# A change to a kernel

A Trainium2 kernel in raw Bass. Each change is traced through the code before it is run; then its result is given, and at the end why.

## The inputs

The reference program's inputs, by name, type and shape:

~~~text
L0_attn_x: float32 [2, 1024, 128]
L0_attn_W_Q: float32 [128, 128]
L0_attn_W_KV: float32 [128, 256]
L0_attn_W1: float32 [128, 128]
L0_attn_b1: float32 [128]
L0_attn_W2: float32 [128, 128]
L0_attn_b2: float32 [128]
L0_ffn_n1_w: float32 [128]
L0_ffn_n2_w: float32 [128]
L0_ffn_wq: float32 [128, 128]
L0_ffn_wk: float32 [128, 128]
L0_ffn_wv: float32 [128, 128]
L0_ffn_wo: float32 [128, 128]
L0_ffn_qn_w: float32 [8]
L0_ffn_kn_w: float32 [8]
L0_ffn_gate_w: float32 [4, 128]
L0_ffn_e0_up: float32 [256, 128]
L0_ffn_e0_down: float32 [128, 256]
L0_ffn_e1_w1: float32 [256, 128]
L0_ffn_e1_w2: float32 [256, 128]
L0_ffn_e1_down: float32 [128, 256]
L0_ffn_e2_l1: float32 [256, 128]
L0_ffn_e2_l2: float32 [256, 256]
L0_ffn_e2_l3: float32 [256, 256]
L0_ffn_e2_l4: float32 [128, 256]
L0_ffn_e3_down: float32 [128, 128]
L0_ffn_e3_up: float32 [256, 128]
L0_ffn_e3_out: float32 [128, 256]
L1_attn_W_K: float32 [16, 64, 128]
L1_attn_W_Q: float32 [16, 64, 128]
L1_attn_W_V: float32 [16, 64, 128]
L1_attn_W_O: float32 [128, 1024]
L1_ffn_Wg: float32 [128, 8]
L1_ffn_W11: float32 [8, 128, 256]
L1_ffn_W12: float32 [8, 128, 256]
L1_ffn_W2: float32 [8, 256, 128]
~~~

## The kernel

This version passes the check below. Parts that the changes do not touch are left out, as marked.

~~~python
from contextlib import ExitStack
import numpy as np
import concourse.bass as bass
from concourse import mybir
F32 = mybir.dt.float32
F32R = mybir.dt.float32r
I32 = mybir.dt.int32
U32 = mybir.dt.uint32
ALU = mybir.AluOpType
ACT = mybir.ActivationFunctionType
AX = mybir.AxisListType
P = 128
B, S, D = 2, 1024, 128
NT = B * S // P
TB = S // P
# ... lines 16 to 20 left out
CS = 64
# ... lines 22 to 29 left out
E0, E1, HID = 4, 8, 256
TILES1 = 40
SLOTS = TILES1 * P
assert TILES1 * P >= 2 * B * S + E1 * (P - 1)
# ... lines 34 to 39 left out
W1_PARTS = [("wq", H1 * HD1), ("wk", H1 * HD1), ("wv", H1 * HD1), ("wo", H1 * HD1), ("gate", E1),
            ("w11", E1 * HID), ("w12", E1 * HID), ("w2", E1 * HID)]
# ... lines 42 to 56 left out
def program(nc, x_in, w0_in, w1_in, out):
    with ExitStack() as ctx:
        def sb(name, shape, dt=F32):
            return ctx.enter_context(nc.sbuf_tensor(name, shape, dt))
# ... lines 61 to 65 left out
        X = sb("X", [P, NT, D])
        XT = sb("XT", [P, B * S + CS])
        ident = sb("ident", [P, P])
        lr_mask = sb("lr_mask", [P, P])
        lr_mask_h = sb("lr_mask_h", [P, P])
        ones = sb("ones", [P, P])
        zero = sb("zero", [P, HG])
        eps = sb("eps", [P, 2])
        stats = sb("stats", [P, NT, 6])
        mv = sb("mv", [P, NT, 2])
        sd = sb("sd", [P, NT])
        rstd = sb("rstd", [P, NT])
        ssq = sb("ssq", [P, NT])
        rms_sd = sb("rms_sd", [P, NT])
        rms_r = sb("rms_r", [P, NT])
        pe_ = sb("pe_", [P, 4, 2, 512])
        HI = pe_[:, :, :, :].rearrange("p h m n -> p (h m n)").rearrange("p (t n) -> p t n", t=NT)
        ZT = pe_[:, 2:4, :, :]
        QZ, SZ = (pe_[:, 2 * a:2 * a + 2, :, :].rearrange("p h m n -> p (h m) n") for a in range(2))
        ots = sb("ots", [P, 2, 512])
        NMH0 = sb("NMH0", [P, HG, 4, 2])
        rz = sb("rz", [P, 2, 16])
        hss, hsd = ots[:, 0, :], ots[:, 1, :]
        wqkv_n = sb("wqkv_n", [P, 3 * D])
        lg = sb("lg", [P, NT, 8])
        lgm = sb("lgm", [P, NT, 8], I32)
        lgx = sb("lgx", [P, NT])
        ge = sb("ge", [P, NT, 8])
        gp = sb("gp", [P, NT, 8])
        gc = ots[:, :, :].rearrange("p a n -> p (a n)").rearrange("p (f n) -> p f n", f=8)
        rank = sb("rank", [P, NT, 8])
        wt0 = sb("wt0", [P, E0, NT])
        wt1 = sb("wt1", [P, E1, NT])
        wsum = sb("wsum", [P, NT])
        with nc.sbuf_tensor("qta", [P, HG, S], F32R) as qta, nc.sbuf_tensor("qtb", [P, HG, S], F32R) as qtb:
            pass
        W1 = sb("W1", [P, W1_N])
        assert W1_N >= 2 * HG * S + 512
        mask_row0 = W1[:, 2 * HG * S:2 * HG * S + 512]
        with ExitStack() as early:
            def sb0(name, shape, dt=F32):
                return early.enter_context(nc.sbuf_tensor(name, shape, dt))
            xc = sb0("xc", [P, 2, CS])
            kvs = sb0("kvs", [P, 2, 4, P])
            kv = kvs[:, 0, :, :]
            vb = sb0("vb", [P, 2, P])
            g1 = sb0("g1", [P, P])
            g2 = sb0("g2", [P, P])
            g3 = sb0("g3", [P, P])
            zb = sb0("zb", [P, 2, P])
            zh = sb0("zh", [P, 2, P])
            th = sb0("th", [P, 2, P])
            sl = sb0("sl", [P, 2, P])
            du = sb0("du", [P, P])
            dd = sb0("dd", [P, P])
            grc = sb0("grc", [P, 8, P])
            gr = grc[:, 0:6, :].rearrange("p (m a) n -> p m a n", m=2)
            STN = 3 * P + 2 * P + 2
            st = sb0("st", [P, STN])
# ... lines 125 to 137 left out
            tmqs = sb0("tmqs", [P, 2, TB, P])
# ... lines 139 to 146 left out
        tmk = area(TB * P).rearrange("p (t n) -> p t n", t=TB)
        tmv = area(TB * P).rearrange("p (t n) -> p t n", t=TB)
# ... lines 149 to 158 left out
        VS = sb("VS", [P, B, TB, P])
# ... lines 160 to 165 left out
        NM = sb("NM", [P, 2 * TB])
        SM = sb("SM", [P, 2, 2 * TB])
        RS = sb("RS", [P, 2 * TB])
# ... lines 169 to 172 left out
        sel = lr_mask_h[:, :].rearrange("p (t e) -> p t e", e=8)
# ... lines 174 to 193 left out
        dve_chain, act_chain, pool_chain = sem("dve_chain"), sem("act_chain"), sem("pool_chain")
# ... lines 195 to 265 left out
        def merge(turns, **streams):
            left = {name: list(items) for name, items in streams.items()}
            order = [left[name].pop(0) for name in turns]
            assert not any(left.values())
# ... lines 270 to 279 left out
        def vector_steps(items):
            vec = []
            for r in items:
                if r[0] == "tk":
                    vec.append(("ka", r[1]))
                elif r[0] == "a":
                    vec.append(("mx", r[1]))
                    c, h, i, k = PIECES0[r[1]]
                    if (c, i, k) == (1, TB - 1, 1):
# ... lines 289 to 365 left out
        m0_dve = Steps(sem("m0_vector"), dve0)
        def unit_freed(u):
            then = units[u][3]
            return (m0_act, ("u", u)) if then == "gelu" else (m0_dve, ("sg", u) if then == "silu" else ("tm", u))
        def two(name):
            return sem(name + "_0"), sem(name + "_1")
        ROUNDS = B * H1 // 2
        TURNS = [(u, k) for u in range(2 * TB) for k in range((u // 2 + 4) // 4)]
        GROUPS = [range(0, 4), range(4, 6), range(6, 8)]
        GROUP_OF = {i: g for g, tiles_ in enumerate(GROUPS) for i in tiles_}
        PAIRS = range(0, TB, 2)
        S_BANK = [u % 4 if u < 8 else 2 * (u % 2) for u in range(2 * TB)]
        S_AFTER = {0: (14,), 1: (14,), 2: (15,), 3: (15,), 8: (4, 5), 9: (6, 7)}
        S_AFTER.update({u: (u - 4,) for u in range(4, 8)})
        S_AFTER.update({u: (u - 2,) for u in range(10, 16)})
        Z_BANK = 6
        RING = (4, 5, 7)
        def steps1(text):
            steps = []
            for word in text.split():
                name = word.rstrip("'+")
                kind = name.rstrip("0123456789.")
                late = word.count("'") - word.count("+")
                steps.append(((kind,) + tuple(int(n) for n in name[len(kind):].split(".")), late))
            return steps
        PE1 = steps1("S0 T14.1' md0' S1 q1+ T13.1' S2 mt0 S3 T15.0' k0+ T14.0' q0+ S4 T15.1' mu1 T1.0 S5 T0.0 pv2' "
                     "T2.0 S6 T3.0 mu0 S7 k1+ gate0+ T5.0 S8 T4.0 T6.0 v1+ S9 mu2 S10 w6' T7.0 w4' S11 T8.0 T8.1 pv0 "
                     "T9.1 T9.0 T10.1 S12 gate1 T10.0 mu3 T11.0 S13 v0+ w0 w2 T11.1 S14 T13.0 S15 T12.1 T12.0 pv1")
        DVE1 = steps1("mx13' x0' tc11.1' x2' mx14' mx15' cm0' ql1 zc1' cm1' mx0 mx1 qr1+ kd1 mx2 gate1 kr0+ mx3 tc15.1' "
                     "cm2' mh1 mx5 tc0.0 mx4 tc1.0 ql0+ zc2' cm3' cm4' cm5' mx6 mh0 mx7 mx8 tc6.0 kd0+ gate0+ mx9 mh2 "
                     "x6' cm7' mx10 x4' cm6' mx11 tc9.1 tc9.0 mx12 gate2 mh3")
        ACT1 = steps1("ex14' tc12.1' tc14.1' ex15' my0' tc13.1' mc0 tc15.0' ex0 gate0 tc14.0' ex1 qr0+ mg1 ex2 ex3 ex4 "
                     "ex5 tc3.0 tc2.0 mg0 ex6 kr1+ tc5.0 ex7 tc4.0 ex8 vc1+ mg2 ex9 tc7.0 tc8.1 tc8.0 ex10 ex11 tc10.1 "
# ... lines 399 to 405 stand in the diff
        def rounds(steps):
            for slot in range(-1, ROUNDS + 1):
                for item, late in steps:
                    r = slot - late
                    if item[0] == "gate":
                        if r == 0:
                            yield item, r
                    elif item[0] == "send":
                        if (item, r) in SENDS:
                            yield item, r
                    elif item[0] == "cm":
                        if r == ROUNDS - 1:
                            yield item, r
                    elif item[0] in MOE:
                        if 0 <= r - MOE_FROM < BATCHES:
                            yield item, r
                    elif 0 <= r < ROUNDS:
                        yield item, r
        scored, turned, weighed, added, staged1 = (
            sem("l1_scores"), sem("l1_turned"), sem("l1_pv"), sem("l1_out_products"), sem("l1_qkv_products"))
        score_max, low_q, dup_k, out_added = (
            sem("l1_max"), sem("l1_q_low"), sem("l1_k_doubled"), sem("l1_out_added"))
        score_exp = sem("l1_exp")
        turned_a, turned_v, z_a, z_v, raw_a, raw_v, val_a, val_v = (
            sem("l1_turned_by_act"), sem("l1_turned_by_dve"), sem("l1_z_by_act"), sem("l1_z_by_dve"),
# ... lines 431 to 434 left out
        chosen, routed = sem("l1_experts_chosen"), sem("l1_tokens_placed")
# ... lines 436 to 441 left out
        combined = two("m1_combined")
# ... lines 443 to 463 left out
        counts(DVE1, mx=score_max, ql=low_q, kd=dup_k, x=out_added, tc=turned_v, zc=z_v, qr=raw_v, kr=raw_v, vc=val_v,
# ... lines 465 to 471 left out
        for item, r in rounds(PE1):
# ... lines 473 to 477 left out
        def after(e, item, r):
            if r >= (MOE_FROM if item[0] in MOE else 0):
                s, n = done1[item, r]
                e.wait_ge(s, n)
# ... lines 482 to 484 left out
        def after_all(e, items, r):
# ... lines 486 to 489 left out
            for n, s in last.values():
# ... lines 491 to 500 left out
        def prob_rows(u, r):
            return PN[:, (2 * TB * r + u) % NPROB, 0:(u // 2 + 1) * P]
# ... lines 503 to 550 left out
        def of_batch(b):
            return slice(b * TB, (b + 1) * TB)
        def head_half(v, b):
            return v[:, b * TB * 32:(b + 1) * TB * 32]
        def head_factors(b):
            def heads_of(lo, hi):
                return QKV[:, of_batch(b), lo:hi].rearrange("p t (h e) -> p t h e", e=HD0)
            inverse = head_half(hss, b).rearrange("p (t h) -> p t h", t=TB).unsqueeze(3).broadcast_to([P, TB, 32, HD0])
            weights = [w0(n).unsqueeze(1).unsqueeze(1).broadcast_to([P, TB, H0, HD0]) for n in ("qn", "kn")]
# ... lines 560 to 566 left out
        def _(sp):
            xs = x_in.rearrange("(t p) d -> p t d", p=P)
            sp.dma_start(X[:, 0:TB, :], xs[:, 0:TB, :]).then_inc(x_loaded, 16)
            sp.dma_start(X[:, TB:NT, :], xs[:, TB:NT, :]).then_inc(x_loaded, 16)
            sp.dma_start(W0[:, :], w0_in).then_inc(w0_loaded, 16)
            sp.wait_ge(s0_dve.sem, s0_dve.at(("zt", 1), TRIPS - 1))
            sp.wait_ge(s0_pe.sem, s0_pe.at(("to", 1), TRIPS - 1))
            for lo, hi in ((0, W1_AT["wv"][1]), W1_AT["gate"]):
                sp.dma_start(W1[:, lo:hi], w1_in[:, lo:hi]).then_inc(w1_loaded, 16)
            sp.wait_ge(wo_zero, 1)
            for lo in range(0, TILES1, H1):
                n = min(H1, TILES1 - lo)
                sp.dma_start(by_expert[lo * P:(lo + n) * P, :].rearrange("(j p) d -> p j d", p=P), WOZ[:, 0:n, :])\
                    .then_inc(slots_cleared, 16)
            sp.wait_ge(slots_cleared, 48)
            pairs = WOZ[:, :, :].rearrange("p (m h) n -> p h m n", h=2)
            lo, hi = W1_AT["wo"]
            for h in range(2):
                rows = slice(h * HD1, (h + 1) * HD1)
                sp.dma_start(pairs[rows, h, :, :], w1_in[rows, lo:hi].rearrange("p (m n) -> p m n", n=D))\
                    .then_inc(wo_loaded, 16)
            lo = W1_AT["w11"][0]
            experts_in = w1_in[:, lo:lo + 3 * E1 * HID].rearrange("p (a n) -> p a n", a=3)
            sp.wait_ge(routed, 1)
            for n in range(BATCHES):
                r = MOE_FROM + n
                after(sp, ("md", 0), r - 2)
                for j in range(4):
                    at = sp.value_load(offs[0:1, 4 * n + j:4 * n + j + 1], min_val=0, max_val=(E1 - 1) * HID)
                    sp.dma_start(WST[:, 4 * (n % 2) + j, :].rearrange("p (a n) -> p a n", a=3),
                                 experts_in[:, :, bass.ds(at, HID)]).then_inc(weights_in[n % 2], 16)
                if n == 0:
                    for k in range(2):
                        sp.wait_ge(dispatched[k], 16 * NT)
                after(sp, ("mt", 0), r - 2)
                sp.dma_start(XGS[:, n % 2, :, :], by_expert[4 * n * P:4 * (n + 1) * P, :].rearrange("(c p) d -> p c d", p=P))\
                    .then_inc(tokens_in[n % 2], 16)
                if n:
                    after(sp, ("my", 0), r - 1)
                    sp.dma_start(expert_out[4 * (n - 1) * P:4 * n * P, :].rearrange("(c p) d -> p c d", p=P),
                                 YS[:, :].rearrange("p (c d) -> p c d", c=4)).then_inc(y_stored, 16)
            after(sp, ("my", 0), MOE_FROM + BATCHES - 1)
            sp.dma_start(expert_out[4 * (BATCHES - 1) * P:SLOTS, :].rearrange("(c p) d -> p c d", p=P),
                         YS[:, :].rearrange("p (c d) -> p c d", c=4)).then_inc(y_stored, 16)
            for b in range(B):
                sp.wait_ge(combined[b], TB)
                sp.dma_start(out[b * S:(b + 1) * S, :].rearrange("(t p) d -> p t d", p=P), X[:, b * TB:(b + 1) * TB, :])                    .then_inc(stored, 16)
            sp.wait_ge(stored, 32)
        @block.gpsimd
        def _(pool):
            count = [0]
            def link(ins):
                count[0] += 1
                ins.then_inc(pool_chain, 1)
                pool.wait_ge(pool_chain, count[0])
            pool.sem_inc(t_pool.sem, t_pool.per_trip)
            link(pool.memset(ident[:, :], 0.0))
            link(pool.affine_select(out=ident[:, :], in_=ident[:, :], compare_op=ALU.not_equal, fill=1.0, base=0,
                                    pattern=[[-1, P]], channel_multiplier=1))
            link(pool.memset(mask_row0, 0.0))
            last = mask_row0[:, 512 - P:512]
            link(pool.affine_select(out=last, in_=last, compare_op=ALU.is_ge, fill=MASKED, base=0,
                                    pattern=[[-1, P]], channel_multiplier=1))
            for m, v in ((lr_mask, -LR), (lr_mask_h, -LR / 2)):
                link(pool.memset(m[:, :], v))
                for half in range(2):
                    rows = m[half * CS:(half + 1) * CS, :].rearrange("p (b s) -> p b s", b=2)
                    link(pool.affine_select(out=rows, in_=rows, compare_op=ALU.is_ge, fill=0.0, base=-1,
                                            pattern=[[0, 2], [1, CS]], channel_multiplier=-1))
            link(pool.memset(ones[:, :], 1.0))
            link(pool.memset(zero[:, :], 0.0))
            link(pool.memset(eps[:, 0:1], LN_EPS))
            link(pool.memset(eps[:, 1:2], RMS_EPS))
            link(pool.memset(okay[:, :], 1.0))
            for tm, at in ((tmk, QM), (tmv, HD0)):
                link(pool.memset(tm, 0.0))
                link(pool.memset(tm.rearrange("p t (h n) -> p t h n", h=HG)[:, :, :, at:at + 1], 1.0))
            pool.memset(tmqs[:, :, :, :], 0.0).then_inc(const_ready, 1)
            pool.wait_ge(const_ready, N_CONST)
            for stack in (qta, qtb):
                ins = pool.tensor_copy(stack[:, :, :], zero[:, :].unsqueeze(2).broadcast_to([P, HG, S]))
            ins.then_inc(a0_zero, 1)
            def ttt(run):
                with pool.Fori(0, CHUNKS) as c:
                    pool.wait_ge(run.mm, c * run.tm + 1)
# ... lines 652 to 659 left out
            def heads(ap, b, g, off):
                v = ap[:, b * TB:(b + 1) * TB, bass.ds(g * (HG * HD0) + off, HG * HD0)]
# ... lines 662 to 683 left out
            def values(trip, b, g):
                wait(pool, s0_pe, ("pv", NB - 1), trip, 1)
                pool.tensor_copy(put(tmv, 0), heads(QKV, b, g, 2 * D)).then_inc(s0_values, 1)
            def diagonals(trip, some):
                for n in some:
                    wait(pool, s0_act, ("ex", n, HG - 1), trip)
                    block = pe_[:, :, n % 2, 0:P]
                    pool.affine_select(out=block, in_=block, compare_op=ALU.is_ge, fill=0.0, base=0,
                                       pattern=[[0, HG], [1, P]], channel_multiplier=-1).then_inc(s0_masked, 1)
            def slot(s, before, b, g, more):
                values(before, b, g)
# ... lines 695 to 720 left out
            values(TRIPS - 1, 1, TRIPS // 2 - 1)
# ... lines 722 to 734 left out
            link(pool.affine_select(out=last, in_=last, compare_op=ALU.is_ge, fill=MASKED, base=0,
                                    pattern=[[-1, P]], channel_multiplier=1))
            link(pool.memset(lower[:, :], 1.0))
            link(pool.affine_select(out=lower[:, :], in_=lower[:, :], compare_op=ALU.is_ge, fill=0.0, base=-1,
# ... lines 739 to 753 left out
            for item, r in rounds(POOL1):
# ... lines 755 to 774 left out
                elif kind == "kl":
                    after(pool, ("kh", c), r)
                    for h in range(2):
                        rows = head_rows(h)
                        ins = pool.tensor_tensor(KB[rows, b, h, cols], RAW[rows, 1, cols],
                                                 KA[rows, b, h, cols].bitcast(F32), ALU.subtract)
# ... lines 781 to 787 left out
            for t in range(NT):
                for k in range(2):
                    if t:
                        pool.wait_ge(fetched[k], 16 * t)
                    pool.indirect_dma_start(YG[t // TB][:, 2 * (t % TB) + k, :], None, expert_out[:, :],
# ... lines 793 to 795 left out
        def _(act):
# ... lines 797 to 818 left out
            def square(b):
                act.wait_ge(qkv_done, TB * (b + 1))
# ... lines 821 to 825 left out
            evict(range(TB))
            square(0)
            evict(range(TB, TB + 4))
            root(0)
            evict(range(TB + 4, NT))
# ... lines 831 to 846 left out
            def slot(order, s, before):
                for r in order:
# ... lines 849 to 858 left out
                    elif r[0] == "copy":
                        _, kind, half, h = r
                        dst = qta if kind == "tq" else qtb
                        rows = slice(32 * h, 32 * h + 32)
                        wait(act, f0_pe, (kind, half), s)
                        act.copy(dst[rows, h, 512 * half:512 * (half + 1)], PS[rows, TURN_BANK, :])\
# ... lines 865 to 918 left out
            for item, r in rounds(ACT1):
                kind = item[0]
                if kind == "ex":
                    u = item[1]
                    after(act, ("mx", u), r)
                    before = (u - NPROB) % (2 * TB)
# ... lines 925 to 956 left out
                elif kind == "gate":
                    gate(1, E1)
# ... lines 959 to 977 left out
        def _(dve):
            count = [0]
            def link(ins):
                count[0] += 1
                ins.then_inc(dve_chain, 1)
                dve.wait_ge(dve_chain, count[0])
# ... lines 984 to 987 left out
            def norm(layer):
                for t in range(NT):
                    if layer == 0:
                        dve.wait_ge(x_loaded, 32)
                    ins = dve.bn_stats(stats[:, t, :], X[:, t, :])
# ... lines 993 to 998 left out
                for t in range(NT):
                    dve.tensor_scalar(to[:, t, :], X[:, t, :], mv[:, t, 0:1], rstd[:, t:t + 1], ALU.subtract,
# ... lines 1001 to 1020 left out
            def head_sums(b):
                dve.wait_ge(hsq, b + 1)
                dve.tensor_reduce(head_half(hss, b).rearrange("p (t h) -> p t h", t=TB),
                                  LO[:, of_batch(b), :].rearrange("p t (h e) -> p t h e", e=HD0), AX.X, ALU.add)\
# ... lines 1025 to 1174 left out
            def check_maxima():
                return dve.tensor_reduce(cmax[:, :], grc[:, 4:8, :], AX.X, ALU.max, apply_absolute_value=True)
            def check_bounds():
                return dve.scalar_tensor_tensor(cin[:, :], cmax[:, 0:2], CONVERGED, cmax[:, 2:4], ALU.mult, ALU.is_ge)
# ... lines 1179 to 1187 left out
            def slot(order, s, before, b, g):
                kta_, tmq = kta[:, b, :], tmqs[:, b, :, :]
                for r in order:
# ... lines 1191 to 1196 left out
                    elif r[0] == "a":
# ... lines 1198 to 1209 left out
                        else:
                            dve.tensor_reduce(dst, piece, AX.X, ALU.max, negate=True).then_inc(f0_dve.sem, 1)
                        if (c, i, k) == (1, TB - 1, 1):
# ... lines 1213 to 1218 left out
                    elif r[0] == "to":
# ... lines 1220 to 1224 left out
                        dst = Z0[:, (1 - b) * TB + 4 * c:(1 - b) * TB + 4 * c + 4, bass.ds(g * (HG * HD0), HG * HD0)]
                        dve.tensor_tensor(dst.rearrange("p t (h e) -> p t h e", h=HG),
                                          ov[:, :, 0:HD0].rearrange("p (i h) n -> p i h n", i=4),
                                          rz[:, c, :].rearrange("p (i h) -> p i h", i=4).unsqueeze(3)
                                          .broadcast_to([P, 4, HG, HD0]), ALU.mult).then_inc(s0_dve.sem, 1)
# ... lines 1230 to 1243 left out
            link(dve.tensor_scalar(finite, finite, 0.0, None, ALU.is_equal))
            link(dve.tensor_reduce(cin[:, 0:1], finite, AX.X, ALU.min))
            link(dve.tensor_reduce(cin[:, 1:2], okay[:, :], AX.X, ALU.min))
            dve.tensor_tensor(cok[:, 0:1], cin[:, 0:1], cin[:, 1:2], ALU.min).then_inc(ttt_okay, 1)
            dve.wait_ge(ttt_sum, 1)
            link(dve.tensor_scalar(flag_f[0:1, 0:1], PS[0:1, 2, 0:1], P - 0.5, None, ALU.is_ge))
            dve.tensor_copy(flag_i[0:1, 0:1], flag_f[0:1, 0:1]).then_inc(ttt_flag, 1)
            dve.wait_ge(ttt_flag, 1)
            settled = dve.value_load(flag_i[0:1, 0:1], min_val=0, max_val=1)
            with dve.If(settled == 0):
                dve.tensor_copy(st[:, :], st0[:, :]).then_inc(ttt_reset, 1)
                dve.wait_ge(ttt_reset, 1)
                ttt(ttt_full)
            with dve.Else():
                dve.nop()
            dve.tensor_copy(cok[:, 1:2], okay[:, 0:1]).then_inc(ttt_settled, 1)
            for c in range(NC):
                dve.wait_ge(ao_ps, c + 1)
                xs = XN[:, 4 * c:4 * c + 4, M_ZERO:D]
                dve.tensor_tensor(xs, PS[:, 4 + c, :].rearrange("p (t n) -> p t n", t=4)[:, :, 0:D - M_ZERO], xs,
                                  ALU.add).then_inc(ao_add, 1)
            dve.wait_ge(ao_add, NC)
            rms(1)
            dve.wait_ge(rms_sq[1], 1)
            link(dve.reciprocal(rms_r[:, :], rms_sd[:, :]))
            for t in range(NT):
                dve.tensor_scalar(Z0[:, t, :], XN[:, t, :], rms_r[:, t:t + 1], None, ALU.mult).then_inc(xf_tile, 1)
            link(dve.scalar_tensor_tensor(X[:, :, :], ST_B2.unsqueeze(1).broadcast_to([P, NT, D]), float(D),
                                          X[:, :, :], ALU.mult, ALU.add))
            for c in range(NC):
                dve.wait_ge(tq_y, c + 1)
                xs = X[:, 4 * c:4 * c + 4, :]
                dve.tensor_tensor(xs, PS[:, c, :].rearrange("p (t n) -> p t n", t=4), xs, ALU.add)\
                    .then_inc(tq_acc, 1)
            dve.wait_ge(tq_acc, NC)
            dve.tensor_tensor(X[:, :, :], X[:, :, :], XN[:, :, :], ALU.add).then_inc(x_plus, 1)
            def gate(layer, experts, wts):
                n = experts
                l, e_, p_ = lg[:, :, 0:n], ge[:, :, 0:n], gp[:, :, 0:n]
                dve.wait_ge(gl_ps[layer], 1)
                bank = ring_bank[("gate", 0), 0] if layer else 6
                ps = PS[:, bank, 0:NT * n].rearrange("p (t e) -> p t e", e=n)
                if layer == 0:
                    link(dve.tensor_copy(p_, ps))
                    link(dve.memset(l, 0.0))
                    link(dve.tensor_tensor(lgm[:, :, 0:n], p_, p_, ALU.is_equal))
                    link(dve.copy_predicated(l, lgm[:, :, 0:n], p_))
                    big = float(np.finfo(np.float32).max)
                    link(dve.tensor_scalar(l, l, big, -big, ALU.min, ALU.max))
                else:
                    dve.tensor_copy(l, ps).then_inc(gl_taken, 1)
                    yield
                    dve.wait_ge(gl_taken, 1)
                def rows(v):
                    return v.unsqueeze(2).broadcast_to([P, NT, n])
                link(dve.tensor_reduce(lgx[:, :], l, AX.X, ALU.max))
                yield
                dve.tensor_tensor(l, l, rows(lgx[:, :]), ALU.subtract).then_inc(gl_sub[layer], 1)
                yield "exp"
                dve.wait_ge(gl_exp[layer], 1)
                link(dve.tensor_reduce(lgx[:, :], e_, AX.X, ALU.add))
                yield
                link(dve.reciprocal(wsum[:, :], lgx[:, :]))
                yield
                link(dve.tensor_tensor(p_, e_, rows(wsum[:, :]), ALU.mult))
                yield
                cmp = gc[:, 0:n, 0:NT * n].rearrange("p f (t e) -> p f t e", e=n)
                link(dve.memset(gc[:, 0:n, 0:NT * n], 0.0))
                yield
                for f in range(n):
                    def other(k):
                        return p_[:, :, f:f + 1].broadcast_to([P, NT, k])
                    if f + 1 < n:
                        ins = dve.tensor_tensor(cmp[:, f, :, f + 1:n], other(n - 1 - f), p_[:, :, f + 1:n],
                                                ALU.is_ge)
                    if f:
                        ins = dve.tensor_tensor(cmp[:, f, :, 0:f], other(f), p_[:, :, 0:f], ALU.is_gt)
                    if f + 1 < n:
                        yield
                link(ins)
                yield
                link(dve.tensor_reduce(rank[:, :, 0:n].rearrange("p t e -> p t e"),
                                       gc[:, 0:n, 0:NT * n].rearrange("p f (t e) -> p t e f", e=n), AX.X, ALU.add))
                yield
                if layer:
                    dve.tensor_scalar(sel[:, :, :], rank[:, :, 0:n], 1.5, None, ALU.is_lt).then_inc(chosen, 1)
                    yield
                link(dve.scalar_tensor_tensor(e_, rank[:, :, 0:n], 1.5, p_, ALU.is_lt, ALU.mult))
                yield
                link(dve.tensor_reduce(lgx[:, :], e_, AX.X, ALU.add))
                yield
                link(dve.tensor_scalar(lgx[:, :], lgx[:, :], 1e-8, None, ALU.add))
                yield
                link(dve.reciprocal(wsum[:, :], lgx[:, :]))
                yield
                dve.tensor_tensor(wts[:, :, :].rearrange("p e t -> p t e"), e_, rows(wsum[:, :]), ALU.mult)\
                    .then_inc(gl_done[layer], 1)
                dve.wait_ge(gl_done[layer], 1)
                if layer:
                    yield
                    yield from placement()
            def placement():
                pads = scr[:, 0:2 * (8 + NT) * E1]
                run = pads.rearrange("p (m t e) -> p m t e", m=2, e=E1)
                at = 2 * (8 + NT) * E1
                pos, pb, eq = (scr[:, at + k * NT * E1:at + (k + 1) * NT * E1].rearrange("p (t e) -> p t e", e=E1)
                               for k in range(3))
                at += 3 * NT * E1
                ends = scr[:, at:at + 24].rearrange("p (m e) -> p m e", m=2)
                two_of = scr[:, at + 24:at + 24 + 3 * NT].rearrange("p (k t) -> p k t", k=3)
                jrow = scr[:, at + 24 + 3 * NT:at + 24 + 3 * NT + TILES1]
                lgw = lg[:, :, :].rearrange("p t e -> p (t e)").rearrange("p (e t) -> p e t", e=E1)
                link(dve.memset(pads, 0.0))
                yield
                link(dve.memset(ends, 0.0))
                yield "prefix"
                dve.wait_ge(prefix_made, 1)
                bank = ring_bank[("gate", 1), 0]
                link(dve.tensor_copy(pos, PS[:, bank, 0:NT * E1].rearrange("p (t e) -> p t e", e=E1)))
                link(dve.tensor_copy(run[:, 0, 8:8 + NT, :], PS[:, bank, NT * E1:2 * NT * E1]
                                     .rearrange("p (t e) -> p t e", e=E1)))
                dve.tensor_copy(jrow, PS[:, bank, 2 * NT * E1:2 * NT * E1 + TILES1]).then_inc(prefix_taken, 1)
# ... lines 1366 to 1374 left out
                link(dve.scalar_tensor_tensor(lgw, of_all.unsqueeze(2).broadcast_to([P, E1, NT]), 1.0 / P,
                                              jrow[:, 0:NT].unsqueeze(1).broadcast_to([P, E1, NT]), ALU.mult, ALU.is_gt))
                yield
                link(dve.tensor_reduce(ends[:, 0, 4:12], lgw, AX.X, ALU.add))
# ... lines 1379 to 1383 left out
                link(dve.scalar_tensor_tensor(pos, ends[:, 1, 3:11].unsqueeze(1).broadcast_to([P, NT, E1]), float(P), pos,
                                              ALU.mult, ALU.add))
                yield
                link(dve.scalar_tensor_tensor(pb, pos, 1.0, sel[:, :, :], ALU.add, ALU.mult))
                yield
                link(dve.tensor_reduce(two_of[:, 0, :], pb, AX.X, ALU.max))
                yield
                link(dve.tensor_reduce(two_of[:, 2, :], pb, AX.X, ALU.add))
# ... lines 1392 to 1394 left out
                link(dve.tensor_scalar(idx[:, :, :].rearrange("p t k -> p k t"), two_of[:, 0:2, :], 1.0, float(SLOTS - 1),
                                       ALU.subtract, ALU.min))
                yield
                by_tile = scr[:, 0:TILES1 * E1].rearrange("p (j e) -> p j e", e=E1)
                link(dve.tensor_tensor(by_tile, ends[:, 1, 4:12].unsqueeze(1).broadcast_to([P, TILES1, E1]),
                                       jrow.unsqueeze(2).broadcast_to([P, TILES1, E1]), ALU.is_le))
                yield
                of_tile = rank[:, :, :].rearrange("p t e -> p (t e)")[:, 0:TILES1]
                link(dve.tensor_reduce(of_tile, by_tile, AX.X, ALU.add))
                yield
                link(dve.tensor_scalar(offs[:, :], of_tile, E1 - 1.0, float(HID), ALU.min, ALU.mult))
                yield
                for k in range(2):
                    link(dve.tensor_tensor(eq, pb, two_of[:, k, :].unsqueeze(2).broadcast_to([P, NT, E1]), ALU.is_equal))
# ... lines 1409 to 1411 left out
                    link(dve.tensor_reduce(w_two[:, :, k], eq, AX.X, ALU.add))
# ... lines 1413 to 1417 left out
            with dve.Fori(0, NC) as c:
                for kind, u in seq0:
                    if kind == "dn":
                        bank = 6 + dn_order.index(u) % 2
                        wait(dve, m0_pe, ("dn", u), c)
                        for i in range(4):
                            if u != dn_order[0]:
                                wait(dve, m0_dve, ("ac", dn_order[dn_order.index(u) - 1], i), c)
                            xs = X[:, bass.ds(c * 4 + i, 1), M_ZERO:D]
                            dve.scalar_tensor_tensor(
                                xs, PS[:, bank, i * P:i * P + D - M_ZERO].unsqueeze(1),
                                wt0[:, u, bass.ds(c * 4 + i, 1)], xs, ALU.mult, ALU.add).then_inc(m0_dve.sem, 1)
                        continue
                    then = units[u][3]
                    m = units[u][0][1]
                    if then == "silu":
                        wait(dve, m0_act, ("u", u), c)
                        dve.scalar_tensor_tensor(hid[:, HU[("e1g", m)], :], e1t[:, m, :], 1.0, PS[:, u % 6, :],
                                                 ALU.add, ALU.mult).then_inc(m0_dve.sem, 1)
                    elif then == "times":
                        wait(dve, m0_pe, ("u", u), c)
                        wait(dve, m0_dve, ("sg", 2 + m), c)
                        dve.scalar_tensor_tensor(hid[:, HU[("e1v", m)], :], hid[:, HU[("e1g", m)], :], 0.5,
                                                 PS[:, u % 6, :], ALU.mult, ALU.mult).then_inc(m0_dve.sem, 1)
            dve.wait_ge(m0_dve.sem, m0_dve.at(dve0[-1], NC - 1))
            norm(1)
            router, held = gate(1, E1, wt1), True
            halves = [0]
            for item, r in rounds(DVE1):
                kind = item[0]
                if kind == "gate":
                    held = False
                elif kind == "cm":
                    for t in (2 * item[1], 2 * item[1] + 1):
                        after(dve, ("x", t % TB // 2 * 2), ROUNDS - 2 + t // TB)
                        for k in range(2):
                            dve.wait_ge(fetched[k], 16 * (t + 1))
                        dve.scalar_tensor_tensor(X[:, t, :], YG[t // TB][:, 2 * (t % TB), :], w_two[:, t, 0:1], X[:, t, :],
                                                 ALU.mult, ALU.add).then_inc(half_combined, 1)
                    for t in (2 * item[1], 2 * item[1] + 1):
                        halves[0] += 1
                        dve.wait_ge(half_combined, halves[0])
                        dve.scalar_tensor_tensor(X[:, t, :], YG[t // TB][:, 2 * (t % TB) + 1, :], w_two[:, t, 1:2],
                                                 X[:, t, :], ALU.mult, ALU.add).then_inc(combined[t // TB], 1)
                elif kind == "mc":
                    after(dve, ("mt", 0), r)
                    for j in range(4):
                        after(dve, ("mu", j), r - 1)
                    dst, src = tokens_to(r)
                    dve.tensor_copy(dst, src).then_inc(tok_v, 1)
                elif kind == "mh":
                    j = item[1]
                    bank = ring_bank[("mu", j), r]
                    after(dve, ("mg", j), r)
                    dve.scalar_tensor_tensor(GV, TH[:, j % 2, :], 1.0, PS[:, bank, 0:2 * P], ALU.add, ALU.mult)\
                        .then_inc(hid_made, 1)
                    after(dve, ("mh", j, "g"), r)
                    after(dve, ("md", 0), r - 1)
                    dve.scalar_tensor_tensor(HB[:, j, :], GV, 0.5, PS[:, bank, 2 * P:4 * P], ALU.mult, ALU.mult)\
                        .then_inc(hid_made, 1)
                elif kind == "my":
                    after(dve, ("md", 0), r)
                    if batch(r):
# ... lines 1481 to 1506 left out
                    after(dve, (kind[0], c), r)
                    after(dve, ("ql" if kind == "qr" else "kl", c), r - 1)
                    dst, src = raw_to(kind[0], c, r)
                    dve.tensor_copy(dst, src).then_inc(raw_v, 1)
                elif kind == "vc":
                    c = item[1]
                    after(dve, ("v", c), r)
                    after(dve, ("pv", 2), r - 2)
                    dst, src = values_to(c, r)
                    dve.tensor_copy(dst, src).then_inc(val_v, 1)
                elif kind in ("ql", "kd"):
                    c, b = item[1], r % 2
                    cols = slice(512 * c, 512 * (c + 1))
                    after(dve, ("qh" if kind == "ql" else "kh", c), r)
                    for h in range(2):
                        rows, others = head_rows(h), head_rows(1 - h)
                        if kind == "ql":
                            ins = dve.tensor_tensor(QA[others, b, h, cols], RAW[rows, 0, cols],
                                                    QA[rows, b, h, cols].bitcast(F32), ALU.subtract)
                        else:
                            ins = dve.tensor_copy(KA[others, b, h, cols], KA[rows, b, h, cols])
                    ins.then_inc(low_q if kind == "ql" else dup_k, 1)
                elif kind == "x":
                    i = item[1]
                    after(dve, ("w", i), r)
                    dve.reciprocal(RS[:, 2 * i:2 * i + 4], SM[:, r % 2, 2 * i:2 * i + 4]).then_inc(out_added, 1)
                    after(dve, ("x", i, "r"), r)
                    after(dve, ("x", i), r - 2)
                    for n in range(4):
                        h, t = n // 2, i + n % 2
                        if h:
                            after(dve, ("x", i, n - 2), r)
                        xs = X[:, TB * (r % 2) + t, :]
                        dve.scalar_tensor_tensor(xs, PS[:, ring_bank[("w", i), r], n * D:(n + 1) * D],
                                                 RS[:, 2 * t + h:2 * t + h + 1], xs, ALU.mult, ALU.add)\
                            .then_inc(out_added, 1)
                for _ in range(ROUTER_STEPS):
                    if not held:
                        held = next(router, None) in ("exp", "prefix")
        @block.tensor
        def _(pe):
            for s in (t_pe, f0_pe, s0_pe, m0_pe):
                pe.sem_inc(s.sem, s.per_trip)
            pe.sem_inc(ttt_full.mm, 1)
            pe.wait_ge(const_ready, N_CONST)
            def turn(layer, src, ready, done, first_bank=0):
                for t in range(NT):
                    if ready is not None:
                        pe.wait_ge(ready, t + 1)
                    ins = pe.transpose(PS[:, first_bank + t // 4, (t % 4) * P:(t % 4 + 1) * P], src[:, t, :],
                                       ident[:, :])
                    if t % 4 == 3:
                        ins.then_inc(done, 1)
            turn(0, XN, ln_done[0], xt_ps[0])
            pe.wait_ge(qkv_w, 1)
            for t in range(NT):
# ... lines 1563 to 1863 left out
            for item, r in rounds(PE1):
                kind = item[0]
                hp, b = r // 2, r % 2
                if kind == "S":
# ... lines 1868 to 1870 left out
                    if u in (0, TB):
                        c = u // TB
# ... lines 1873 to 1925 left out
                elif kind == "v":
# ... lines 1927 to 1929 left out
                    for t in range(4):
                        x0 = b * S + (4 * c + t) * P
                        ins = pe.matmul(PS[:, ring_bank[item, r], t * P:(t + 1) * P], XT[:, x0:x0 + P], W1[:, at:at + P],
                                        start=True, stop=True)
                    ins.then_inc(staged1, 1)
                elif item == ("gate", 0):
                    after_ring(pe, item, r)
                    gate(1, w1("gate"), E1, ring_bank[item, r])
                elif item == ("gate", 1):
                    bank = ring_bank[item, r]
                    pe.wait_ge(chosen, 1)
                    after_ring(pe, item, r)
                    taken_by = sel[:, :, :].rearrange("p t e -> p (t e)")
                    n = NT * E1
# ... lines 1944 to 1983 left out
def layout(i):
    g = {k: np.asarray(v) for k, v in i.items()}
    a, f = "L0_attn_", "L0_ffn_"
    rows = lambda v: np.broadcast_to(v[None, :], (P, v.shape[0]))
    w0 = {
        "wq_ttt": g[a + "W_Q"], "wk_ttt": g[a + "W_KV"][:, :D], "wv_ttt": g[a + "W_KV"][:, D:],
        "w1": g[a + "W1"], "w2": g[a + "W2"], "w2t": g[a + "W2"].T,
        "b1_rows": rows(g[a + "b1"]), "b2_rows": rows(g[a + "b2"]), "b1_col": g[a + "b1"], "b2_col": g[a + "b2"],
        "n1": g[f + "n1_w"], "n2": g[f + "n2_w"], "qn": rows(g[f + "qn_w"]), "kn": rows(g[f + "kn_w"]),
# ... lines 1993 to 1999 left out
    w1 = {
# ... lines 2001 to 2003 left out
        "w2": g["L1_ffn_W2"].reshape(E1, 2, P, D).transpose(2, 0, 1, 3),
    }
    return g["L0_attn_x"].reshape(B * S, D), pack(W0_PARTS, w0), pack(W1_PARTS, w1)
def kernel(**inputs):
    from concourse import bacc
    from concourse.bass_utils import run_bass_kernel_spmd
# ... lines 2010 to 2017 left out
~~~

## The check

Each version is built for the chip and then run in the instruction-level simulator with its race detector on. The run must end, and the outputs must be finite and agree with the reference within bounds. A version can fail by a data race, a semaphore race, a deadlock, NaN or inf, wrong values, a read of memory that it has not written, or a refusal by the build. The simulator fills memory that was never written with NaN and refuses most reads of bytes that still belong to an earlier tile. The race detector takes semaphore waits and drains, with what follows from them, as order. Queue order serves between TensorE's matmuls and transposes, except in the row-tile case below; on another engine it does not order a compute instruction's write after an earlier compute instruction's read, whatever the distance. It also counts as data races, when nothing orders them, two engines on one PSUM bank and 32-partition quadrant, reads included; two matmuls from different row tiles of one tiling mode into one bank and quadrant; and two Pool instructions in which different Q7 cores both read or both write the same 16 partitions, the cores being counted from each operand's start partition. A wait on an engine's compute instruction covers its earlier compute instructions. Most reads of SBUF or PSUM bytes last written under another tensor's name are refused, padding included.

## Change 1, to the kernel above

~~~diff
--- before.py
+++ after.py
@@ -399,7 +399,7 @@
                      "zc0 tc10.0 mg3 tc11.0 ex12 vc0+ ex13 tc13.0 tc12.0")
         POOL1 = steps1("kh1' qh1' send1 kh0 qh0 kl0 kl1' send0")
         MOE_FROM, BATCHES = 4, TILES1 // 4
-        ROUTER_STEPS = 2
+        ROUTER_STEPS = 1
         MOE = ("mt", "mc", "mu", "mg", "mh", "md", "my")
         SENDS = {(("send", 0), 2): range(0, 12), (("send", 1), 3): range(12, 16),
                  (("send", 0), 3): range(16, 28), (("send", 1), 4): range(28, 32)}
~~~

### Trace

1. The diff has one hunk. `ROUTER_STEPS` goes from 2 to 1, so the DVE loop `for _ in range(ROUTER_STEPS)` resumes the generator `gate(1, E1, wt1)` once per DVE1 item instead of twice. Touched indirectly: positions of all router instructions in the DVE stream, with `gl_taken`, `gl_sub`, `chosen`, `prefix_made`, `prefix_taken`, `routed`, and the tiles `lg`, `ge`, `gp`, `gc`, `scr`. No shape or bank number alters.

2. The generator is gated. `held` starts True. A "gate" item runs `held = False`, and `held = next(router, None) in ("exp", "prefix")` closes it again at two yields. In `rounds`, a gate is yielded only `if r == 0`, so each gate word occurs once: `gate0+` in slot -1, `gate1` and `gate2` in slot 0. Three openings serve a start and two holds. Question: is each hold reached before the opening meant for it?

3. Size of ROUNDS: `slots_cleared` waits for 48, three DMAs over 40 tiles, so H1 lies between 14 and 19, and ROUNDS = B * H1 // 2 is at least 14. Items with r = 1 therefore exist in slot 0, while primed items (r = -1), `mh` (r < MOE_FROM) and `cm` do not.

4. First hold. Slot -1 emits `qr1+ kr0+ ql0+ kd0+ gate0+`. At gate0 step 1 runs (copy, `gl_taken`). Slot 0 starts `ql1`: step 2 (reduce over `lgx`); `mx0`: step 3 (subtract, `gl_sub`), which yields "exp" and holds. `mx1 qr1+ kd1 mx2` pass without steps, then `gate1` opens. This hold is met in time. ACT's `gate0` follows its `ex0`, and `ex0` already needs `mx0`, so the subtract placed after `mx0` makes no cycle there.

5. Steps from "exp" to "prefix", counted by yields: sum reduce 1, reciprocal 2, product 3, memset of `gc` 4. The loop over f with n = 8 yields for f = 0 to 6, giving 5 to 11; f = 7 falls through to `link(ins)` and yield 12. Rank reduce 13, `sel` with `chosen` 14, masked product 15, reduce 16, add of 1e-8 17, reciprocal 18, weights with `gl_done` 19. Then `placement`: memset of `pads` 20, memset of `ends` and `yield "prefix"` 21.

6. Items of slot 0 from gate1, one step each: gate1 1, kr0+ 2, mx3 3, mx5 4, tc0.0 5, mx4 6, tc1.0 7, ql0+ 8, mx6 9, mx7 10, mx8 11, tc6.0 12, kd0+ 13, mx9 14, mx10 15, mx11 16, tc9.1 17, tc9.0 18, mx12 19. Then `gate2` sets `held = False`, already False, and runs step 20. With two steps per item, 21 was reached at mx8, well ahead of gate2; the old constant agrees.

7. `mh3` is not emitted in slot 0. Slot 1 begins with `mx13'` at r = 0, which runs step 21, receives "prefix", and sets `held = True`. No gate item has r = 0 again, so nothing resets it. The generator is never resumed, and the printed code after the loop goes straight to `@block.tensor` with no drain of `router`.

8. Consequence: everything after `yield "prefix"` is missing from the DVE stream: the wait on `prefix_made`, the copy with `.then_inc(prefix_taken, 1)`, and the writes of `idx`, `offs` and `w_two`. SP has `sp.wait_ge(routed, 1)`, the semaphore named "l1_tokens_placed"; the increment is in unprinted lines, but placement itself has not been emitted. SP then loads no expert weights or tokens, and the layer-1 MoE on the PE from round 4 has no inputs. DVE's `cm` waits on `fetched` cannot be met either. A read of unwritten `idx` would sit behind such waits.

9. Does `chosen` hang earlier? It comes at step 14, after `mx9`; PE's `gate1` follows S12, and DVE reached mx9 needing only S9. That closes: PE passes it. The later release of that ring bank depends on the copy that never comes, its `after_ring` body being unprinted.

10. Weighing: the missing second half of the router is certain on every schedule, since emission order is fixed in Python. The forecast is a hang on waits whose increments were never emitted, unless a builder check on semaphore counts speaks first.

Verdict before the run: it deadlocks (chance of passing: 3 in 100).

### Result

The version deadlocked.

~~~text
DeadlockException: Deadlock detected!
simulate(): machine quiescent with 34 timeline(s) still parked — deadlock:
  core 0 I-1096: parked on SemWait { wait: SyncWait { sync_type: semaphore, id: 149, ant_name: Some("l1_raw_by_dve"), wait_mode: sem_ge_imm, wait_value: Some(6), wait_reg: None }, receive_overhead_ns: 8 }
  core 0 I-16684: parked on SemWait { wait: SyncWait { sync_type: semaphore, id: 157, ant_name: Some("l1_prefix_taken"), wait_mode: sem_ge_imm, wait_value: Some(1), wait_reg: None }, receive_overhead_ns: 29 }
  core 0 I-3526: parked on SemWait { wait: SyncWait { sync_type: semaphore, id: 138, ant_name: Some("l1_qkv_products"), wait_mode: sem_ge_imm, wait_value: Some(12), wait_reg: None }, receive_overhead_ns: 8 }
  core 0 I-68: parked on SemWait { wait: SyncWait { sync_type: semaphore, id: 159, ant_name: Some("l1_tokens_placed"), wait_mode: sem_ge_imm, wait_value: Some(1), wait_reg: None }, receive_overhead_ns: 0 }
  core 0 I-9428: parked on SemWait { wait: SyncWait { sync_type: semaphore, id: 137, ant_name: Some("l1_out_products"), wait_mode: sem_ge_imm, wait_value: Some(1), wait_reg: None }, receive_overhead_ns: 7 }
[cut]
~~~

## Trying a fix

Step 7 holds: `l1_prefix_taken` >= 1 and `l1_tokens_placed` >= 1 stay parked because `gate2` opened before "prefix". Resume 21 must come before `gate2`. Moving `gate1` after `mx1` adds `qr1+ kd1 mx2`, so it falls on `tc9.0`; `gate2` stays put.

~~~diff
--- before.py
+++ after.py
@@ -392,5 +392,5 @@
                      "T2.0 S6 T3.0 mu0 S7 k1+ gate0+ T5.0 S8 T4.0 T6.0 v1+ S9 mu2 S10 w6' T7.0 w4' S11 T8.0 T8.1 pv0 "
                      "T9.1 T9.0 T10.1 S12 gate1 T10.0 mu3 T11.0 S13 v0+ w0 w2 T11.1 S14 T13.0 S15 T12.1 T12.0 pv1")
-        DVE1 = steps1("mx13' x0' tc11.1' x2' mx14' mx15' cm0' ql1 zc1' cm1' mx0 mx1 qr1+ kd1 mx2 gate1 kr0+ mx3 tc15.1' "
+        DVE1 = steps1("mx13' x0' tc11.1' x2' mx14' mx15' cm0' ql1 zc1' cm1' mx0 mx1 gate1 qr1+ kd1 mx2 kr0+ mx3 tc15.1' "
                      "cm2' mh1 mx5 tc0.0 mx4 tc1.0 ql0+ zc2' cm3' cm4' cm5' mx6 mh0 mx7 mx8 tc6.0 kd0+ gate0+ mx9 mh2 "
                      "x6' cm7' mx10 x4' cm6' mx11 tc9.1 tc9.0 mx12 gate2 mh3")
~~~

The "exp" hold still falls at `mx0`, before `gate1`, and the "prefix" hold now falls at `tc9.0`, before `gate2`, which resumes the router where the passing kernel did. DVE meets the `gl_exp` wait earlier, but ACT needs only `ex0` before its own gate. The remaining risks are the exact count without slack and the later end of placement, whose scratch may share bytes with left-out work; it likely ends in slot 1, before the sends. Chance of passing: 84 in 100.

The patched version passed the check.

The pass confirms that `ROUTER_STEPS = 1` works once the "prefix" hold precedes `gate2`; the patched version was not run on a chip. The patch cures the fault, with `ROUTER_STEPS` still at 1. "Without slack" is false: `mx12` stands spare. "ACT needs only `ex0`" omits slot -1's `qr0+ kr1+ vc1+ vc0+`. Shared scratch was a guess at left-out lines. `gate1` after `mx0` would keep the hold order too.

## Why change 1 failed

A gate word stores no opening: `held = False` on an open router changes nothing, so each hold must be reached before its own word. That follows from the plain Python that emits the DVE stream. Before the change, two steps per item brought the "prefix" hold to `mx8`, well before `gate2`. A chip would hang too, since the increments are absent from the program; the Trainium skill, "Debugging Trainium Hangs", names unsatisfiable semaphore waits as a cause.

The trace in hindsight. Steps 5 to 7 decide it, and the recount agrees with them.

Step 9 says DVE reached mx9 "needing only S9". The items before it also wait on `gl_exp`, in the router step at `gate1`, and on `("kh", c)` at `kd0+`. The conclusion that PE passes `chosen` still fits the message.

Step 9's remark on the ring bank rests on the unprinted `after_ring`. It is likely where the run stops first, in slot 0 at `v0+`, the twelfth of the q, k and v products. Step 8's expert rounds from 4 on and its `cm` waits lie later and were not reached. The result settles step 8's open point on `routed`: its count stays short of 1.

To carry over. When a generator is interleaved with a schedule that releases its holds at fixed words, recount resumptions against items for the new rate: a release that comes before its hold is lost, and unless a later release follows the hold, the rest of the generator is never emitted.
